# A change to a kernel

A Trainium2 kernel in raw Bass. Each change is traced through the code before it is run; then its result is given, and at the end why.

## The inputs

From the reference program:

~~~python
kernel_name = 'mk_lm_tower_d1_tok_ids256_r4_93c154'
~~~

The reference program's inputs, by name, type and shape:

~~~text
x: int32 [16, 1024]
L0_tok_W1: float32 [64, 128]
L0_tok_b1: float32 [128]
L0_tok_ln_g: float32 [128]
L0_tok_ln_b: float32 [128]
L0_tok_W2: float32 [128, 64]
L0_tok_b2: float32 [64]
L0_ffn_route_id: int32 [64]
L0_ffn_Wi: float32 [128, 64]
L0_ffn_bi: float32 [128]
L0_ffn_Wr: float32 [2, 16, 128, 128]
L0_ffn_br: float32 [2, 16, 128]
L0_ffn_Ws: float32 [2, 1, 128, 128]
L0_ffn_bs: float32 [2, 1, 128]
L0_ffn_Wo: float32 [64, 128]
L0_ffn_bo: float32 [64]
~~~

## The kernel

This version passes the check below. Parts that the changes do not touch are left out, as marked.

~~~python
import math
from contextlib import ExitStack
import concourse.bass as bass
from concourse import mybir
ALU = mybir.AluOpType
ACT = mybir.ActivationFunctionType
AX = mybir.AxisListType
F32 = mybir.dt.float32
F16 = mybir.dt.float16
BF16 = mybir.dt.bfloat16
I32 = mybir.dt.int32
F32R = mybir.dt.float32r
B, T, D, H = 16, 1024, 64, 128
P = 128
NT = T // P
HALF = T // 2
NG = 4
GROUP = T // NG
E = 16
EROW = 2 * H + 2
CHUNK = 4
TABLE_STEPS = 2 + 3 + 4 * (E // CHUNK)
PARTS = 2
ROWS = 2 * PARTS * PARTS
EPS = 1e-5
TINY = 1e-30
PREP_FOLD = 5
GW_STEPS = 1 + 4 + 2 + 2
PREP_VAR = 18
PREP_PARTS = 25
ENTRY = 4 * H + 2
WI_SCALE = 64.0
def tower(nc, x, w1, b1, ln_g, ln_b_col, w2, b2x2, route, wi_t, bi, experts, shared, wo_t, box2, row_mask, out):
    ctx = ExitStack()
    with ctx:
        def sb(name, shape, dt=F32):
            return ctx.enter_context(nc.sbuf_tensor(name, shape, dt))
        def sem(name):
            return ctx.enter_context(nc.semaphore(name))
        def next_place():
            return -(-nc.sbuf_base // 32) * 32
# ... lines 42 to 45 left out
        sb("shared_place", [P, B * T], BF16)
        def at(name, shape, dt, offset):
            return nc.alloc_sbuf_tensor_at(name, shape, dt, offset=shared_at + offset)
        mlp_x = at("mlp_x", [P, B // 2, HALF], F16, 0)
# ... lines 50 to 52 left out
        h2 = at("h2", [P, T], F32, 12 * T)
        h2_hi = at("h2_hi", [P, T], F32R, 16 * T)
        h2_lo = at("h2_lo", [P, T], F32R, 20 * T)
        h3 = at("h3", [P, T], F32, 24 * T)
        ident = sb("ident", [P, P])
# ... lines 58 to 68 left out
        wo_sb = sb("wo_sb", [H, D])
        bo_sb = sb("bo_sb", [P, 1])
        mask_sb = sb("mask_sb", [1, 2 * PARTS, ROWS])
        mask16 = sb("mask16", [1, 2 * PARTS, P], F16)
        shared_sb = sb("shared_sb", [P, 1, EROW])
        table = sb("table", [P, E + 1, ENTRY], F32R)
        route_i = sb("route_i", [1, B * NG], I32)
        route_f = sb("route_f", [1, 3, B * NG])
        route_e = sb("route_e", [1, B * NG], I32)
        x_sb = sb("x_sb", [P, P], I32)
        probs_at = next_place()
        probs = sb("probs", [P, NT, T])
        prep = [probs_at + 4 * 4 * T]
        def early(name, shape, dt=F32):
            place = nc.alloc_sbuf_tensor_at(name, shape, dt, offset=prep[0])
            prep[0] += 4 * math.prod(shape[1:])
            assert prep[0] <= probs_at + 4 * NT * T
            return place
        fold = early("fold", [P, 3, H])
        fold2 = early("fold2", [P, 3, H])
        stat = sb("stat", [P, 12])
        tok_a = early("tok_a", [P, 3, P])
        tok_v = early("tok_v", [P, P])
        tok_y = early("tok_y", [P, 4, P])
        mr = early("mr", [P, 2, P])
        mr_part = early("mr_part", [P, PARTS, 2, P], F16)
        gw = sb("gw", [1, 2, H])
        gw_part = sb("gw_part", [1, PARTS, 2, H], F16)
        mlp_w = sb("mlp_w", [P, H], F16)
        warm = sb("warm", [P, 3])
        h_t = sb("h_t", [P, 2, HALF])
        h_all = sb("h_all", [P, B * NT * D])
        h_sum = sb("h_sum", [P, B * NT])
        xn = sb("xn", [P, 2, NT * D])
        xsq = sb("xsq", [P, NT * D])
        hl = sb("hl", [P, NT, 2 * D], F16)
        hi_lo = sb("hi_lo", [P, 2, T], F16)
        lo_hi = sb("lo_hi", [P, 2, T], F16)
        lnstat = sb("lnstat", [P, 2, 3, NT])
        minus_half = sb("minus_half", [P, NT])
        eps_sb = sb("eps_sb", [P, NT])
        d_inv = sb("d_inv", [P, NT])
        mean = sb("mean", [P, NT])
        denom = sb("denom", [P, 2, NT])
        rdenom = sb("rdenom", [P, NT])
        ctx_t = sb("ctx_t", [P, HALF])
        ctx_n = sb("ctx_n", [P, NT * D])
        yn = sb("yn", [P, NT * D])
        ysq = sb("ysq", [P, NT * D])
        hl2 = sb("hl2", [P, 2, NT * D], F16)
        yn_t = sb("yn_t", [P, 2, HALF], F16)
        y_t = sb("y_t", [P, HALF])
        y_out = sb("y_out", [P, 2, NT * D])
        ps_s = ctx.enter_context(nc.psum_tensor("ps_s", [P, 2, T], F32))
        ps_o = ctx.enter_context(nc.psum_tensor("ps_o", [P, HALF], F32))
        ps_a = ctx.enter_context(nc.psum_tensor("ps_a", [P, HALF], F32))
        ps_b = ctx.enter_context(nc.psum_tensor("ps_b", [P, HALF], F32))
        ps_c = ctx.enter_context(nc.psum_tensor("ps_c", [P, HALF], F32))
        hid = (ps_o, ps_a)
        tps = (ps_b, ps_c)
        staging = stage[:, :].rearrange("p (e r) -> p e r", r=EROW)
        scratch = nc.dram_tensor("mlp_rows", [ROWS, B * T], F16, kind="Internal").ap()
# ... lines 131 to 140 left out
        s_scratch = sem("s_scratch")
        s_rows = sem("s_rows")
        s_route = sem("s_route")
        s_wi = sem("s_wi")
        s_table = sem("s_table")
        s_half = sem("s_half")
        s_hid = sem("s_hid")
        s_gelu = sem("s_gelu")
        s_w2 = sem("s_w2")
        s_ht = [sem(f"s_ht{e}") for e in range(2)]
        s_htt = sem("s_htt")
        s_h = sem("s_h")
        LN = ("sum", "cen", "sq", "ssq", "var", "rstd", "norm", "hi", "lo")
        n1 = {k: sem(f"s_n1_{k}") for k in LN}
        n2 = {k: sem(f"s_n2_{k}") for k in LN[1:]}
        s_turned = sem("s_turned")
        s_hilo = [sem(f"s_hilo{i}") for i in range(2)]
        s_lohi = [sem(f"s_lohi{i}") for i in range(2)]
        s_ynt = sem("s_ynt")
        s_ytn = sem("s_ytn")
        s_score = sem("s_score")
        s_exp = sem("s_exp")
        s_pv = sem("s_pv")
        s_ctx = sem("s_ctx")
        s_ctxt = sem("s_ctxt")
        s_rden = sem("s_rden")
        s_ctxn = sem("s_ctxn")
        s_mean = sem("s_mean")
        s_mid = sem("s_mid")
        s_in = sem("s_in")
        s_h1 = sem("s_h1")
        s_h1_hi = sem("s_h1_hi")
        s_h1_lo = sem("s_h1_lo")
        s_h2_hi = sem("s_h2_hi")
        s_h2_lo = sem("s_h2_lo")
        s_l1 = sem("s_l1")
        s_h2 = sem("s_h2")
        s_l2 = sem("s_l2")
        s_h3 = sem("s_h3")
        s_wo = sem("s_wo")
# ... lines 181 to 186 left out
        def wait(eng, s, n):
            if not isinstance(n, int) or n > 0:
                eng.wait_ge(s, n)
        def pipeline(eng, turn, first, last, turns):
            def whole(i):
                turn(i, i % 2, lambda d: 0 <= i + d < B)
            for i in range(first):
                whole(i)
            with eng.Fori(0, (last + 1 - first) // 2) as pair:
                turn(pair * 2 + first, first % 2, lambda d: True)
                turn(pair * 2 + (first + 1), (first + 1) % 2, lambda d: True)
            for i in range(last + 1, turns):
                whole(i)
        STEPS = B // 2
        MAIN_LOOP = (4, B - 3, B)
        QUADS = 4
        B1, B2, B3 = B - 1, B - 2, B - 3
        Q1, Q2, Q3 = B1 % 2, B2 % 2, B3 % 2
        def rows(quad):
            return slice(quad * P // QUADS, (quad + 1) * P // QUADS)
        def store_rows(eng, copy):
            eng.dma_start(scratch.rearrange("(c n) (p f) -> c p n f", c=PARTS, f=P)[copy],
                          mr_part[:, :, :, :].rearrange("p n k f -> p (n k) f")).then_inc(s_scratch, 16)
        def load_rows(eng, quads):
            eng.wait_ge(s_scratch, 32)
            eng.wait_ge(s_zero, 1)
            for quad in quads:
                tokens = scratch.rearrange("r (u k t) -> k r u t", k=QUADS, t=HALF)
                eng.dma_start(mlp_x[quad * P // QUADS:(quad + 1) * P // QUADS:P // QUADS // ROWS, :, :], tokens[quad]).then_inc(s_rows, 16)
        def tiles(ap):
            return ap.rearrange("p (k d) -> p k d", d=D)
        def halves(ap):
            return ap.rearrange("p (j f d) -> p f j d", f=2, d=D)
        def by_half(ap):
            return ap.rearrange("p (f j d) -> p f j d", f=2, d=D)
        def group_bank(banks, g):
            if len(banks) == NG:
                return banks[g][:, 0:GROUP]
            return banks[g // 2][:, (g % 2) * GROUP:(g % 2 + 1) * GROUP]
        def by_parity(ap):
            return ap[:, :].rearrange("p (j f t) -> p f j t", f=2, t=P)
        def over_d(ap):
            return ap.unsqueeze(2).to_broadcast([P, NT, D])
        def batch(ap, i, n=NT * D):
            return ap[:, bass.ts(i, n)]
        @block.sync
        def _(sp):
# ... lines 234 to 241 left out
            def turned(b, q):
                wait(sp, n1["lo"], b + 1)
                wait(sp, s_score, 8 * (b - 1))
                sp.sem_inc(s_turned, 1)
                sp.dma_start_transpose(hi_lo[:, q, :].rearrange("p (k t) -> p k t", t=P),
                                       hl[:, :, :].rearrange("p k d -> p (k d)")).then_inc(s_hilo[q], 16)
            def swap(b, q):
                sp.wait_ge(s_hilo[q], (b - q) * 8 + 16)
                sp.dma_start(lo_hi[0:D, q, :], hi_lo[D:P, q, :]).then_inc(s_lohi[q], 16)
                sp.dma_start(lo_hi[D:P, q, :], hi_lo[0:D, q, :]).then_inc(s_lohi[q], 16)
            def turned_y(b):
                wait(sp, s_in, 2 * b)
                wait(sp, n2["lo"], b + 1)
                sp.sem_inc(s_turned, 1)
                sp.dma_start_transpose(yn_t[:, :, :].rearrange("p s (j t) -> p (s j) t", t=P),
                                       hl2[:, :, :].rearrange("p s k -> p (s k)")).then_inc(s_ynt, 16)
            def select(b, q):
                wait(sp, s_h3, 4 * (b - 1))
                for g in range(NG):
                    e = sp.value_load(route_e[0:1, bass.ds(b * NG + g, 1)], min_val=0, max_val=E)
                    sp.dma_start(wsel[:, q, g, :].bitcast(F32), table[:, bass.ds(e, 1), :].bitcast(F32))\
                      .then_inc(s_sel[q], 16)
            def store(b, q):
                wait(sp, s_out, b + 1)
                sp.dma_start(out[bass.ds(b, 1), :, :].rearrange("o (k p) d -> p (o k) d", p=P),
                             tiles(y_out[:, q, :])).then_inc(s_store[q], 16)
            for b in range(2):
                turned(b, b)
# ... lines 270 to 295 left out
        def _(pool):
# ... lines 297 to 299 left out
            for m in (ident, ident16):
                pool.affine_select(out=m[:, :], in_=m[:, :], compare_op=ALU.not_equal, fill=1.0, base=0,
                                   pattern=[[-1, P]], channel_multiplier=1).then_inc(s_ident, 1)
            pool.memset(minus_half[:, :], -0.5).then_inc(s_half, 1)
            pool.memset(eps_sb[:, :], EPS).then_inc(s_half, 1)
            pool.memset(d_inv[:, :], 1.0 / D).then_inc(s_half, 1)
            steps = [0]
            def step(ins):
                steps[0] += 1
                ins.then_inc(s_gw, 1)
                pool.wait_ge(s_gw, steps[0])
# ... lines 311 to 316 left out
            for quad in range(QUADS):
                by_row = mask16[:, :, rows(quad)].rearrange("o t (r s) -> o t r s", r=ROWS)[:, :, :, 0]
                step(pool.tensor_copy(by_row, mask_sb[:, :, :]))
            pool.wait_ge(s_prep, PREP_PARTS)
            for n in range(2):
                step(pool.tensor_tensor(gw[:, n, :], fold[0:1, n, :], ln_g_sb[:, :], ALU.mult))
            step(pool.tensor_copy(gw_part[:, 0], gw[:, :, :]))
            step(pool.tensor_tensor(gw_part[:, 1], gw[:, :, :], gw_part[:, 0], ALU.subtract))
            assert steps[0] == GW_STEPS
            def rstd(n, s, b):
                wait(pool, s["ssq"], b + 1)
                wait(pool, s["norm"], b)
                pool.tensor_tensor(lnstat[:, n, 1, :], lnstat[:, n, 0, :], eps_sb[:, :], ALU.add)\
                    .then_inc(s["var"], 1)
                wait(pool, s["var"], b + 1)
                pool.tensor_tensor(lnstat[:, n, 2, :], lnstat[:, n, 1, :], minus_half[:, :], ALU.pow)\
                    .then_inc(s["rstd"], 1)
            def low(s, x_n, x_hi, x_lo, b):
                wait(pool, s["hi"], b + 1)
                pool.tensor_tensor(x_lo, tiles(x_n), x_hi, ALU.subtract).then_inc(s["lo"], 1)
            def low_x(b, q):
                low(n1, xn[:, q, :], hl[:, :, 0:D], hl[:, :, D:2 * D], b)
            def low_y(b):
                low(n2, yn[:, :], tiles(hl2[:, 0, :]), tiles(hl2[:, 1, :]), b)
            def split_h2(b, f):
                h = slice(f * HALF, (f + 1) * HALF)
                wait(pool, s_l2, 2 * b)
                wait(pool, s_h2, 4 * b + 2 * f + 2)
                pool.tensor_copy(h2_hi[:, h], h2[:, h]).then_inc(s_h2_hi, 2)
                wait(pool, s_h2_hi, NG * b + 2 * f + 2)
                pool.tensor_tensor(h2_lo[:, h], h2[:, h], h2_hi[:, h].bitcast(F32), ALU.subtract).then_inc(s_h2_lo, 2)
            def middle(b):
                pool.tensor_tensor(mean[:, :], h_sum[:, bass.ts(b, NT)], d_inv[:, :], ALU.mult).then_inc(s_mean, 1)
                wait(pool, s_mean, b + 1)
                wait(pool, n2["norm"], b + 1)
                pool.tensor_tensor(tiles(batch(h_all, b)), tiles(batch(h_all, b)), over_d(mean[:, :]), ALU.add)\
                    .then_inc(s_mid, 1)
            pool.wait_ge(s_half, 3)
            for b in range(2):
                rstd(0, n1, b)
                low_x(b, b)
            def turn(i, q, has):
                if has(1) and not (isinstance(i, int) and i == 0):
                    low_x(i + 1, 1 - q)
                if has(-1):
                    rstd(1, n2, i - 1)
                    low_y(i - 1)
                if has(2):
                    rstd(0, n1, i + 2)
                if has(-1):
                    middle(i - 1)
            pipeline(pool, turn, *MAIN_LOOP)
            rstd(1, n2, B1)
            middle(B1)
            for f in range(2):
                split_h2(B2, f)
        @block.tensor
        def _(pe):
            def keep_awake(n, bank):
                for _ in range(n):
                    pe.matmul(bank, ident16[:, :], ident16[:, :].unsqueeze(1).to_broadcast([P, HALF // P, P]),
                              start=True, stop=True)
            pe.wait_ge(s_load["w1"], 32)
            pe.wait_ge(s_ones, 1)
            pe.matmul(ps_a[:, 0:H], ones[:, :], w1_sb[:, :], start=True, stop=True).then_inc(s_usum, 1)
            pe.matmul(ps_a[:, H:2 * H], ones[0:1, :], b1_sb[:, :], start=True, stop=True).then_inc(s_usum, 1)
            pe.wait_ge(s_ident, 4)
            keep_awake(36, ps_c[:, :])
            pe.wait_ge(s_gw, GW_STEPS)
            for v in range(2):
                for n in range(PARTS):
                    t = PARTS * v + n
                    m = pe.matmul(ps_b[:, 0:H], mask16[:, t, :], gw_part[:, n, v, :],
                                  start=(t == 0), stop=(t == 2 * PARTS - 1))
            m.then_inc(s_gw_rows, 1)
            keep_awake(14, ps_c[:, :])
            pe.wait_ge(s_gw_rows, 2)
            pe.wait_ge(s_rows, 16 * QUADS)
# ... lines 395 to 438 left out
            def context(i, q, chunks):
                for c in chunks:
                    if c == 0:
                        wait(pe, s_ctx, i)
                    wait(pe, s_exp, 8 * i + c + 1)
                    for f in range(2):
                        m = pe.matmul(ps_o[f * D:(f + 1) * D, :], xn[:, q, c * D:(c + 1) * D],
                                      probs[:, c, f * HALF:(f + 1) * HALF], start=(c == 0), stop=(c == NT - 1))
                    m.then_inc(s_pv, 1)
            def ctx_transposes(b):
                wait(pe, s_ctx, b + 1)
                wait(pe, s_out, b - 2)
                for j in range(NT // 2):
                    m = pe.transpose(ps_c[:, j * P:(j + 1) * P], ctx_t[:, j * P:(j + 1) * P], ident[:, :])
                m.then_inc(s_ctxt, 1)
            def yn_transposes(b, bank):
                wait(pe, n2["norm"], b + 1)
                for j in range(NT // 2):
                    m = pe.transpose(bank[:, j * P:(j + 1) * P], yn[:, j * P:(j + 1) * P], ident[:, :])
                m.then_inc(s_ytn, 1)
            def inner(b):
                if isinstance(b, int) and b == B1:
                    pe.wait_ge(n2["hi"], B)
                else:
                    pe.wait_ge(s_ynt, b * 16 + 16)
                wait(pe, s_h2, 4 * b)
                for n, (t, s) in enumerate(((0, 0), (1, 0), (0, 1))):
                    if n == 2 and isinstance(b, int) and b == B1:
                        pe.wait_ge(n2["lo"], B)
                    for f, bank in enumerate((ps_a, ps_b)):
                        m = pe.matmul(bank[:, :], wi_part[f * D:(f + 1) * D, t, :], yn_t[f * D:(f + 1) * D, s, :],
                                      start=(n == 0), stop=(n == 2))
                        if n == 2:
                            m.then_inc(s_in, 1)
            def layer(b, q, n, hi_there, lo_there, x_hi, x_lo, done, banks):
                per = len(banks) // 2
                for g in range(NG):
                    wait(pe, hi_there, NG * b + g + 1)
                    o = group_bank(banks, g)
                    hi, lo = (x[:, g * GROUP:(g + 1) * GROUP] for x in (x_hi, x_lo))
                    w_hi, w_lo = (wsel[:, q, g, (2 * t + n) * H:(2 * t + n + 1) * H] for t in range(2))
                    if per == 2 and n == 1:
                        wait(pe, s_h2, 4 * b + g + 1)
                    pe.matmul(o, w_hi, hi, start=True, stop=False)
                    pe.matmul(o, w_lo, hi, start=False, stop=False)
                    wait(pe, lo_there, NG * b + g + 1)
                    m = pe.matmul(o, w_hi, lo, start=False, stop=True)
                    if per == 2 or g % 2 == 1:
                        m.then_inc(done, 1)
            def layer1(b, q, banks):
                pe.wait_ge(s_sel[q], (b - q) * 32 + 64)
                layer(b, q, 0, s_h1_hi, s_h1_lo, h1_hi, h1_lo, s_l1, banks)
            def layer2(b, q, banks):
                layer(b, q, 1, s_h2_hi, s_h2_lo, h2_hi, h2_lo, s_l2, banks)
            def outer(b, bank):
                for f in range(2):
                    wait(pe, s_h3, 4 * b + 2 * f + 2)
                    m = pe.matmul(bank[f * D:(f + 1) * D, :], wo_sb[:, :], h3[:, f * HALF:(f + 1) * HALF],
                                  start=True, stop=True)
                m.then_inc(s_wo, 1)
            def y_transposes(b, bank):
                wait(pe, s_y, b + 1)
                for j in range(NT // 2):
                    m = pe.transpose(bank[:, j * P:(j + 1) * P], y_t[:, j * P:(j + 1) * P], ident[:, :])
                m.then_inc(s_ytt, 1)
            EARLY, LATE = range(NT // 2), range(NT // 2, NT)
            def turn(i, q, has):
# ... lines 506 to 529 left out
                if has(-3):
                    y_transposes(i - 3, ps_c)
                if has(-2):
                    wait(pe, s_h3, 4 * (i - 2))
                    layer1(i - 2, q, (ps_a, ps_b))
            pipeline(pe, turn, *MAIN_LOOP)
            bank = [ps_s[:, s, f * HALF:(f + 1) * HALF] for s in range(2) for f in range(2)]
            context(B1, Q1, LATE)
            inner(B2)
            ctx_transposes(B1)
            layer2(B3, Q3, bank[0:2])
            outer(B3, bank[2])
            pe.wait_ge(s_h1, 2 * (B2 + 1))
            layer1(B2, Q2, (ps_a, ps_b))
            y_transposes(B3, bank[3])
            pe.wait_ge(s_ctxn, B)
            keep_awake(1, ps_c[:, :])
            yn_transposes(B1, ps_o)
            keep_awake(3, ps_c[:, :])
            inner(B1)
            keep_awake(4, ps_c[:, :])
            pe.wait_ge(s_h3, 4 * (B3 + 1))
            pe.wait_ge(s_y, B3 + 1)
            pe.wait_ge(s_out, B3 + 1)
            layer1(B1, Q1, bank)
            pe.wait_ge(s_h1, 2 * B)
            layer2(B2, Q2, (ps_a, ps_b))
            layer2(B1, Q1, bank)
            pe.wait_ge(n2["lo"], B)
            outer(B2, ps_o)
            keep_awake(2, ps_c[:, :])
            outer(B1, ps_c)
            y_transposes(B2, ps_a)
            y_transposes(B1, ps_b)
        @block.scalar
        def _(act):
            act.dma_start(x_sb[:, :], x.rearrange("b (q f) -> (b q) f", f=P)).then_inc(s_load["x"], 16)
            act.dma_start(ln_g_sb[:, :], ln_g).then_inc(s_load["rows"], 16)
            act.dma_start(ln_b_sb[:, :], ln_b_col).then_inc(s_load["ln_b"], 16)
            act.dma_start(route_i[:, :], route).then_inc(s_load["route"], 16)
# ... lines 570 to 574 left out
            act.wait_ge(s_half, 2)
            act.activation(warm[:, 2:3], eps_sb[:, 0:1], ACT.Sqrt).then_inc(s_warm, 1)
            act.wait_ge(s_prep, PREP_VAR)
            act.activation(tok_y[:, 0, :], tok_v[:, :], ACT.Sqrt).then_inc(s_root, 1)
            act.activation(warm[:, 0:1], eps_sb[:, 0:1], ACT.Gelu).then_inc(s_warm, 1)
            act.wait_ge(s_prep, PREP_PARTS)
            store_rows(act, 1)
            load_rows(act, (2, 3))
            act.wait_ge(s_gw_rows, 1)
            act.activation(mlp_w[:, :], ps_b[:, 0:H], ACT.Identity).then_inc(s_gw_rows, 1)
            act.wait_ge(s_load["ln_b"], 16)
            act.wait_ge(s_load["w2"], 32)
            def mlp_step(u):
                if u >= 2:
                    b = 2 * (u - 2) + 1
                    wait(act, s_w2, b + 1)
                    wait(act, s_htt, b - 1)
                    act.activation(h_t[:, 1, :], hid[1][:, :], ACT.Identity, bias=b2_sb[:, :]).then_inc(s_ht[1], 1)
                if u < STEPS:
                    for e in range(2):
# ... lines 595 to 603 left out
            def square(s, dst, b):
                wait(act, s["cen"], b + 1)
                wait(act, s["ssq"], b)
                act.activation(dst[:, :], batch(h_all, b), ACT.Square, scale=float(D) ** -0.5).then_inc(s["sq"], 1)
            for u in range(STEPS + 2):
                mlp_step(u)
            act.activation(warm[:, 1:2], eps_sb[:, 0:1], ACT.Exp).then_inc(s_warm, 1)
            act.wait_ge(s_w2, B)
            def exps(i, q, g):
                for c in (2 * g, 2 * g + 1):
                    if c == 0:
                        wait(act, s_rden, i - 1)
                    wait(act, s_score, 8 * i + c + 1)
                    wait(act, s_pv, 8 * (i - 1) + c + 1)
                    act.activation(probs[:, c, :], ps_s[:, c % 2, :], ACT.Exp, scale=float(D) ** -0.5,
                                   accum_out=denom[:, q, c:c + 1]).then_inc(s_exp, 1)
            def inner_relus(b, parities=(0, 1)):
                for f in parities:
                    bank = (ps_a, ps_b)[f]
                    wait(act, s_in, 2 * b + f + 1)
                    wait(act, s_h1_lo, NG * b)
                    act.activation(by_parity(h1)[:, f], bank[:, :].rearrange("p (j t) -> p j t", t=P), ACT.Relu,
                                   bias=bi_sb[:, :], scale=1.0 / WI_SCALE).then_inc(s_h1, 1)
            def relus(b, q, n, dst, src_done, read, per, done, banks):
                for g in range(NG):
                    if len(banks) == NG:
                        wait(act, src_done, 2 * b + g + 1)
                    elif g % 2 == 0:
                        wait(act, src_done, 2 * b + g // 2 + 1)
                    if g == 0:
                        wait(act, read, per * b)
                        act.wait_ge(s_sel[q], (b - q) * 32 + 64)
                    act.activation(dst[:, g * GROUP:(g + 1) * GROUP],
                                   group_bank(banks, g), ACT.Relu,
                                   bias=wsel[:, q, g, 4 * H + n:4 * H + n + 1].bitcast(F32)).then_inc(done, 1)
            def relus1(b, q, banks):
                relus(b, q, 0, h2, s_l1, s_h2_lo, NG, s_h2, banks)
            def relus2(b, q, banks):
                relus(b, q, 1, h3, s_l2, s_wo, 1, s_h3, banks)
            def add_bo(b, bank):
                wait(act, s_wo, b + 1)
                wait(act, s_ytt, b)
                act.activation(y_t[:, :], bank, ACT.Identity, bias=bo_sb[:, :]).then_inc(s_y, 1)
            def turn(i, q, has):
                if has(0):
# ... lines 649 to 655 left out
                if has(-1):
                    square(n2, ysq, i - 1)
                if has(-3):
                    relus2(i - 3, 1 - q, (ps_a, ps_b))
                if has(0):
                    exps(i, q, 2)
                if has(-3):
                    add_bo(i - 3, ps_c[:, :])
                if has(0):
                    exps(i, q, 3)
                if has(-2):
                    relus1(i - 2, q, (ps_a, ps_b))
            pipeline(act, turn, *MAIN_LOOP)
            bank = [ps_s[:, s, f * HALF:(f + 1) * HALF] for s in range(2) for f in range(2)]
            inner_relus(B2)
            square(n2, ysq, B1)
            relus2(B3, Q3, bank[0:2])
            add_bo(B3, bank[2])
            relus1(B2, Q2, (ps_a, ps_b))
            inner_relus(B1, parities=(0,))
            relus1(B1, Q1, bank)
            relus2(B2, Q2, (ps_a, ps_b))
            relus2(B1, Q1, bank)
            add_bo(B2, ps_o[:, :])
            add_bo(B1, ps_c[:, :])
        @block.vector
        def _(dve):
            done = [0]
            def step(ins, chained=True):
                done[0] += 1
                ins.then_inc(s_prep, 1)
                if chained:
                    dve.wait_ge(s_prep, done[0])
            dve.memset(ones[:, :], 1.0).then_inc(s_ones, 1)
            dve.memset(mlp_x[:, :, :], 0.0).then_inc(s_zero, 1)
            dve.wait_ge(s_load["x"], 16)
            step(dve.tensor_scalar(tok_a[:, 0, :], x_sb[:, :], 1.0 / 127.5, -1.0, ALU.mult, ALU.add))
            step(dve.tensor_scalar(tok_a[:, 1, :], tok_a[:, 0, :], -1.0, None, ALU.mult))
            step(dve.tensor_tensor(tok_a[:, 2, :], tok_a[:, 0, :], tok_a[:, 1, :], ALU.max))
            dve.wait_ge(s_usum, 2)
            rows = ps_a[:, 0:2 * H].rearrange("p (v h) -> p v h", h=H)
            step(dve.tensor_reduce(stat[:, 0:2], rows, AX.X, ALU.add))
            step(dve.scalar_tensor_tensor(fold[:, 0:2, :], stat[:, 0:2].unsqueeze(2).to_broadcast([P, 2, H]), -1.0 / H,
                                          rows, ALU.mult, ALU.add))
            assert done[0] == PREP_FOLD, done[0]
            step(dve.tensor_tensor(fold2[:, 0:2, :], fold[:, 0:2, :], fold[:, 0:1, :].to_broadcast([P, 2, H]),
                                   ALU.mult))
            step(dve.tensor_reduce(stat[:, 4:6], fold2[:, 0:2, :], AX.X, ALU.add))
            step(dve.tensor_scalar(stat[:, 6:7], stat[:, 4:5], TINY, None, ALU.max))
# ... lines 705 to 729 left out
            def entry(ins, chained=True):
                made[0] += 1
                ins.then_inc(s_table, 1)
                if chained:
                    dve.wait_ge(s_table, made[0])
# ... lines 735 to 742 left out
            def experts_to_table(n):
                m, e = staging[:, n:n + CHUNK, :], slice(n, n + CHUNK)
                added = shared_sb[:, :, :].to_broadcast([P, CHUNK, EROW])
                entry(dve.tensor_tensor(m, m, added, ALU.add))
                entry(dve.tensor_copy(hi[:, e], m[:, :, 0:2 * H]))
                entry(dve.tensor_tensor(lo[:, e], m[:, :, 0:2 * H], hi[:, e].bitcast(F32), ALU.subtract), chained=False)
                entry(dve.tensor_copy(bias[:, e].bitcast(F32), m[:, :, 2 * H:]), chained=False)
            experts_to_table(0)
            experts_to_table(CHUNK)
            def mlp_step(u):
                if u >= 2:
                    for e in range(2):
                        b = 2 * (u - 2) + e
                        wait(dve, s_htt, b + 1)
                        dve.tensor_copy(by_half(batch(h_all, b)), halves(tps[e][:, :])).then_inc(s_h, 1)
                if 1 <= u <= STEPS:
                    b = 2 * (u - 1)
                    wait(dve, s_w2, b + 1)
                    wait(dve, s_htt, b - 1)
                    dve.tensor_scalar(h_t[:, 0, :], hid[0][:, :], b2_sb[:, :], None, ALU.add).then_inc(s_ht[0], 1)
                if u == 2:
                    dve.wait_ge(s_h, 2)
# ... lines 765 to 769 left out
                    norm_x(0, 0)
                    squares(0, n1, 1, xsq)
                if u == 6:
                    norm_x(1, 1)
            def centre(b):
                x = tiles(batch(h_all, b))
                total = h_sum[:, bass.ts(b, NT)]
                dve.tensor_reduce(total, x, AX.X, ALU.add).then_inc(n1["sum"], 1)
                wait(dve, n1["sum"], b + 1)
                dve.scalar_tensor_tensor(x, over_d(total), -1.0 / D, x, ALU.mult, ALU.add).then_inc(n1["cen"], 1)
            def squares(n, s, b, x_sq):
                wait(dve, s["sq"], b + 1)
                wait(dve, s["var"], b)
                dve.tensor_reduce(lnstat[:, n, 0, :], tiles(x_sq[:, :]), AX.X, ALU.add).then_inc(s["ssq"], 1)
            def norm(n, s, b, x_n):
                wait(dve, s["rstd"], b + 1)
                dve.tensor_tensor(tiles(x_n), tiles(batch(h_all, b)), over_d(lnstat[:, n, 2, :]), ALU.mult)\
                   .then_inc(s["norm"], 1)
                wait(dve, s["norm"], b + 1)
            def norm_x(b, q):
                norm(0, n1, b, xn[:, q, :])
                if not isinstance(b, int) or b >= 1:
                    dve.wait_ge(s_hilo[1 - q], (b - 1 - (1 - q)) * 8 + 16)
                dve.tensor_copy(hl[:, :, 0:D], tiles(xn[:, q, :])).then_inc(n1["hi"], 1)
            def norm_y(b):
                wait(dve, n2["lo"], b)
                norm(1, n2, b, yn[:, :])
                if not isinstance(b, int) or b >= 1:
                    dve.wait_ge(s_ynt, b * 16)
                dve.tensor_copy(hl2[:, 0, :], yn[:, :]).then_inc(n2["hi"], 1)
            dve.wait_ge(s_load["w2"], 32)
            for u in range(STEPS + 2):
                mlp_step(u)
            dve.wait_ge(s_h, B)
            dve.wait_ge(s_load["route"], 16)
            dve.tensor_scalar(route_f[:, 0, :], route_i[:, :], -float(E), None, ALU.add).then_inc(s_route, 1)
            dve.tensor_scalar(route_f[:, 1, :], route_i[:, :], 0.0, None, ALU.is_ge).then_inc(s_route, 1)
            dve.wait_ge(s_route, 2)
            dve.scalar_tensor_tensor(route_f[:, 2, :], route_i[:, :], float(E - 1), route_f[:, 1, :],
                                     ALU.is_le, ALU.mult).then_inc(s_route, 1)
            dve.wait_ge(s_route, 3)
            dve.tensor_tensor(route_f[:, 1, :], route_f[:, 0, :], route_f[:, 2, :], ALU.mult).then_inc(s_route, 1)
            dve.wait_ge(s_route, 4)
            dve.tensor_scalar(route_e[:, :], route_f[:, 1, :], float(E), None, ALU.add).then_inc(s_route, 2)
            dve.wait_ge(s_load["ffn"], 16 * 5)
            dve.tensor_scalar(wi_part[:, 0, :], wi_sb[:, :], WI_SCALE, None, ALU.mult).then_inc(s_wi, 1)
            dve.wait_ge(s_wi, 1)
            dve.scalar_tensor_tensor(wi_part[:, 1, :], wi_sb[:, :], WI_SCALE, wi_part[:, 0, :],
                                     ALU.mult, ALU.subtract).then_inc(s_wi, 2)
            def high(b, g, n, src, hi, there, per, read, done):
                wait(dve, read, 2 * b)
                wait(dve, there, per * b + (g + n) * per // NG)
                h = slice(g * GROUP, (g + n) * GROUP)
                dve.tensor_copy(hi[:, h], src[:, h]).then_inc(done, n)
            def rest(b, g, n, src, hi, lo, hi_done, done):
                h = slice(g * GROUP, (g + n) * GROUP)
                wait(dve, hi_done, NG * b + g + n)
                dve.tensor_tensor(lo[:, h], src[:, h], hi[:, h].bitcast(F32), ALU.subtract).then_inc(done, n)
            def high1(b, g, n):
                wait(dve, s_h1, 2 * b + 2)
                high(b, g, n, h1, h1_hi, s_h1, 2, s_l1, s_h1_hi)
            def low1(b, g, n):
                rest(b, g, n, h1, h1_hi, h1_lo, s_h1_hi, s_h1_lo)
            def high2(b, g, n):
                high(b, g, n, h2, h2_hi, s_h2, 4, s_l2, s_h2_hi)
            def low2(b, g, n):
                rest(b, g, n, h2, h2_hi, h2_lo, s_h2_hi, s_h2_lo)
            def result(b, q, bank):
                wait(dve, s_ytt, b + 1)
                wait(dve, s_mid, b + 1)
                if not isinstance(b, int) or b >= 2:
                    dve.wait_ge(s_store[q], (b - q) * 8)
                dve.tensor_tensor(by_half(y_out[:, q, :]), halves(bank), by_half(batch(h_all, b)), ALU.add)\
                   .then_inc(s_out, 1)
            def ctx_out(b):
                wait(dve, s_pv, 8 * (b + 1))
                wait(dve, s_ctxt, b)
                dve.tensor_copy(ctx_t[:, :], ps_o[:, :]).then_inc(s_ctx, 1)
            def attended(b, q):
                wait(dve, s_exp, 8 * (b + 1))
                dve.reciprocal(rdenom[:, :], denom[:, q, :]).then_inc(s_rden, 1)
                wait(dve, s_rden, b + 1)
                wait(dve, s_ctxt, b + 1)
                rd = rdenom[:, :].rearrange("p (f j) -> p f j", f=2).unsqueeze(3).to_broadcast([P, 2, NT // 2, D])
                dve.tensor_tensor(by_half(ctx_n[:, :]), halves(ps_c[:, :]), rd, ALU.mult).then_inc(s_ctxn, 1)
                wait(dve, s_ctxn, b + 1)
                dve.tensor_tensor(batch(h_all, b), batch(h_all, b), ctx_n[:, :], ALU.add).then_inc(n2["cen"], 1)
            def turn(i, q, has):
                if has(-3):
                    for f in range(2):
                        high2(i - 3, 2 * f, 2)
                        low2(i - 3, 2 * f, 2)
                if has(-4):
                    result(i - 4, q, ps_c[:, :])
                if has(2):
                    centre(i + 2)
                if has(-1):
                    ctx_out(i - 1)
                if has(1) and not (isinstance(i, int) and i == 0):
                    norm_x(i + 1, 1 - q)
                if isinstance(i, int) and i < 2:
                    experts_to_table((2 + i) * CHUNK)
                if isinstance(i, int) and i == 1:
                    assert made[0] == TABLE_STEPS, made[0]
                if has(-1):
                    attended(i - 1, 1 - q)
# ... lines 876 to 878 left out
                if has(-1):
                    squares(1, n2, i - 1, ysq)
                if has(-2):
                    high1(i - 2, 2, 2)
                    low1(i - 2, 2, 2)
                if has(2):
                    squares(0, n1, i + 2, xsq)
                if has(-1):
                    norm_y(i - 1)
            pipeline(dve, turn, *MAIN_LOOP)
            bank = [ps_s[:, s, f * HALF:(f + 1) * HALF] for s in range(2) for f in range(2)]
            for f in range(2):
                high2(B3, 2 * f, 2)
                low2(B3, 2 * f, 2)
            result(B - 4, Q2, ps_c[:, :])
            ctx_out(B1)
            attended(B1, Q1)
            high1(B2, 0, 2)
            squares(1, n2, B1, ysq)
            low1(B2, 0, 2)
            high1(B2, 2, 2)
            low1(B2, 2, 2)
            wait(dve, n2["lo"], B1)
            norm(1, n2, B1, yn[:, :])
            result(B3, Q3, bank[3])
            wait(dve, s_ytn, 1)
            wait(dve, s_in, 2 * B1)
            dve.tensor_copy(yn_t[:, 0, :], ps_o[:, :]).then_inc(n2["hi"], 1)
            wait(dve, n2["hi"], B)
            dve.tensor_tensor(yn_t[:, 1, :], ps_o[:, :], yn_t[:, 0, :], ALU.subtract).then_inc(n2["lo"], 1)
            wait(dve, s_in, 2 * B)
            wait(dve, s_h1_lo, NG * B1)
            dve.tensor_scalar(by_parity(h1)[:, 1], ps_b[:, :].rearrange("p (j t) -> p j t", t=P), 1.0 / WI_SCALE,
                              bi_sb[:, :], ALU.mult, ALU.add).then_inc(s_h1, 1)
            wait(dve, s_h1, 2 * B)
            wait(dve, s_l1, 2 * B1)
            for g in range(NG):
                h = slice(g * GROUP, (g + 1) * GROUP)
                dve.tensor_scalar(h1_hi[:, h], h1[:, h], 0.0, None, ALU.max).then_inc(s_h1_hi, 1)
                wait(dve, s_h1_hi, NG * B1 + g + 1)
                dve.scalar_tensor_tensor(h1_lo[:, h], h1[:, h], 0.0, h1_hi[:, h].bitcast(F32), ALU.max, ALU.subtract)\
                   .then_inc(s_h1_lo, 1)
            for g in range(NG):
                high2(B1, g, 1)
                low2(B1, g, 1)
            result(B2, Q2, ps_a)
            result(B1, Q1, ps_b)
def kernel(x, L0_tok_W1, L0_tok_b1, L0_tok_ln_g, L0_tok_ln_b, L0_tok_W2, L0_tok_b2, L0_ffn_route_id,
           L0_ffn_Wi, L0_ffn_bi, L0_ffn_Wr, L0_ffn_br, L0_ffn_Ws, L0_ffn_bs, L0_ffn_Wo, L0_ffn_bo):
    import numpy as np
    import concourse.bacc as bacc
    from concourse.bass_utils import run_bass_kernel_spmd
    def col(v):
        return np.asarray(v).reshape(-1, 1)
    row_mask = np.zeros((ROWS, 2 * PARTS), np.float32)
    for r in range(ROWS):
        row_mask[r, PARTS * (r % 2) + r // (2 * PARTS)] = 1.0
    wr = np.transpose(np.asarray(L0_ffn_Wr), (3, 1, 0, 2)).reshape(H, E, 2 * H)
    br = np.transpose(np.asarray(L0_ffn_br), (2, 1, 0))
    ws = np.transpose(np.asarray(L0_ffn_Ws)[:, 0], (2, 0, 1)).reshape(H, 2 * H)
    bs = np.transpose(np.asarray(L0_ffn_bs)[:, 0], (1, 0))
    arrays = {
        "x": np.asarray(x),
        "w1": np.asarray(L0_tok_W1),
        "b1": np.asarray(L0_tok_b1).reshape(1, -1),
        "ln_g": np.asarray(L0_tok_ln_g).reshape(1, -1),
        "ln_b_col": col(L0_tok_ln_b),
        "w2": np.asarray(L0_tok_W2),
        "b2x2": col(np.concatenate([L0_tok_b2, L0_tok_b2])),
        "route": np.asarray(L0_ffn_route_id).reshape(1, -1),
        "wi_t": np.asarray(L0_ffn_Wi).T,
        "bi": col(L0_ffn_bi),
        "experts": np.concatenate([wr, br], axis=2),
        "shared": np.concatenate([ws, bs], axis=1),
        "wo_t": np.asarray(L0_ffn_Wo).T,
        "box2": col(np.concatenate([L0_ffn_bo, L0_ffn_bo])),
        "row_mask": row_mask.T.reshape(1, 2 * PARTS, ROWS),
    }
    nc = bacc.Bacc("TRN2", target_bir_lowering=False, num_devices=1)
    given, args = {}, []
    for name, a in arrays.items():
        a = np.ascontiguousarray(a)
        given[f"in_{name}"] = a
        args.append(nc.dram_tensor(f"in_{name}", a.shape, mybir.dt.from_np(a.dtype), kind="ExternalInput").ap())
    args.append(nc.dram_tensor("out_h", (B, T, D), F32, kind="ExternalOutput").ap())
    tower(nc, *args)
    r = run_bass_kernel_spmd(nc, [given], core_ids=[0])
    return r.results[0]["out_h"]
~~~

## The check

Each version is built for the chip and then run in the instruction-level simulator with its race detector on. The run must end, and the outputs must be finite and agree with the reference within bounds. A version can fail by a data race, a semaphore race, a deadlock, NaN or inf, wrong values, a read of memory that it has not written, or a refusal by the build. The simulator fills memory that was never written with NaN and refuses most reads of bytes that still belong to an earlier tile.

## Change 1, to the kernel above

~~~diff
--- before.py
+++ after.py
@@ -78,6 +78,8 @@
         x_sb = sb("x_sb", [P, P], I32)
         probs_at = next_place()
         probs = sb("probs", [P, NT, T])
+        h2_hi_end = nc.alloc_sbuf_tensor_at("h2_hi_end", [P, T], F32R, offset=probs_at)
+        h2_lo_end = nc.alloc_sbuf_tensor_at("h2_lo_end", [P, T], F32R, offset=probs_at + 4 * T)
         prep = [probs_at + 4 * 4 * T]
         def early(name, shape, dt=F32):
             place = nc.alloc_sbuf_tensor_at(name, shape, dt, offset=prep[0])
@@ -104,7 +106,7 @@
         hl = sb("hl", [P, NT, 2 * D], F16)
         hi_lo = sb("hi_lo", [P, 2, T], F16)
         lo_hi = sb("lo_hi", [P, 2, T], F16)
-        lnstat = sb("lnstat", [P, 2, 3, NT])
+        lnstat = sb("lnstat", [P, 2, 2, NT])
         minus_half = sb("minus_half", [P, NT])
         eps_sb = sb("eps_sb", [P, NT])
         d_inv = sb("d_inv", [P, NT])
@@ -150,7 +152,7 @@
         s_ht = [sem(f"s_ht{e}") for e in range(2)]
         s_htt = sem("s_htt")
         s_h = sem("s_h")
-        LN = ("sum", "cen", "sq", "ssq", "var", "rstd", "norm", "hi", "lo")
+        LN = ("sum", "cen", "sq", "ssq", "rstd", "norm", "hi", "lo")
         n1 = {k: sem(f"s_n1_{k}") for k in LN}
         n2 = {k: sem(f"s_n2_{k}") for k in LN[1:]}
         s_turned = sem("s_turned")
@@ -326,11 +328,8 @@
             def rstd(n, s, b):
                 wait(pool, s["ssq"], b + 1)
                 wait(pool, s["norm"], b)
-                pool.tensor_tensor(lnstat[:, n, 1, :], lnstat[:, n, 0, :], eps_sb[:, :], ALU.add)\
-                    .then_inc(s["var"], 1)
-                wait(pool, s["var"], b + 1)
-                pool.tensor_tensor(lnstat[:, n, 2, :], lnstat[:, n, 1, :], minus_half[:, :], ALU.pow)\
-                    .then_inc(s["rstd"], 1)
+                pool.scalar_tensor_tensor(lnstat[:, n, 1, :], lnstat[:, n, 0, :], EPS, minus_half[:, :],
+                                          ALU.add, ALU.pow).then_inc(s["rstd"], 1)
             def low(s, x_n, x_hi, x_lo, b):
                 wait(pool, s["hi"], b + 1)
                 pool.tensor_tensor(x_lo, tiles(x_n), x_hi, ALU.subtract).then_inc(s["lo"], 1)
@@ -338,18 +337,10 @@
                 low(n1, xn[:, q, :], hl[:, :, 0:D], hl[:, :, D:2 * D], b)
             def low_y(b):
                 low(n2, yn[:, :], tiles(hl2[:, 0, :]), tiles(hl2[:, 1, :]), b)
-            def split_h2(b, f):
-                h = slice(f * HALF, (f + 1) * HALF)
-                wait(pool, s_l2, 2 * b)
-                wait(pool, s_h2, 4 * b + 2 * f + 2)
-                pool.tensor_copy(h2_hi[:, h], h2[:, h]).then_inc(s_h2_hi, 2)
-                wait(pool, s_h2_hi, NG * b + 2 * f + 2)
-                pool.tensor_tensor(h2_lo[:, h], h2[:, h], h2_hi[:, h].bitcast(F32), ALU.subtract).then_inc(s_h2_lo, 2)
-            def middle(b):
+            def middle(b, x_m):
                 pool.tensor_tensor(mean[:, :], h_sum[:, bass.ts(b, NT)], d_inv[:, :], ALU.mult).then_inc(s_mean, 1)
                 wait(pool, s_mean, b + 1)
-                wait(pool, n2["norm"], b + 1)
-                pool.tensor_tensor(tiles(batch(h_all, b)), tiles(batch(h_all, b)), over_d(mean[:, :]), ALU.add)\
+                pool.tensor_tensor(tiles(x_m), tiles(batch(h_all, b)), over_d(mean[:, :]), ALU.add)\
                     .then_inc(s_mid, 1)
             pool.wait_ge(s_half, 3)
             for b in range(2):
@@ -364,12 +355,21 @@
                 if has(2):
                     rstd(0, n1, i + 2)
                 if has(-1):
-                    middle(i - 1)
+                    wait(pool, n2["norm"], i)
+                    middle(i - 1, batch(h_all, i - 1))
             pipeline(pool, turn, *MAIN_LOOP)
+            wait(pool, n2["cen"], B)
+            middle(B1, xn[:, Q1, :])
             rstd(1, n2, B1)
-            middle(B1)
-            for f in range(2):
-                split_h2(B2, f)
+            wait(pool, s_l2, 2 * B2)
+            wait(pool, s_h2, 4 * B2 + 2)
+            pool.tensor_copy(h2_hi[:, 0:HALF], h2[:, 0:HALF]).then_inc(s_h2_hi, 2)
+            wait(pool, s_h2_hi, NG * B2 + 2)
+            pool.tensor_tensor(h2_lo[:, 0:HALF], h2[:, 0:HALF], h2_hi[:, 0:HALF].bitcast(F32), ALU.subtract)\
+                .then_inc(s_h2_lo, 2)
+            wait(pool, s_h2_hi, NG * B2 + 4)
+            pool.tensor_tensor(h2_lo[:, HALF:T], h2[:, HALF:T], h2_hi[:, HALF:T].bitcast(F32), ALU.subtract)\
+                .then_inc(s_h2_lo, 2)
         @block.tensor
         def _(pe):
             def keep_awake(n, bank):
@@ -477,6 +477,8 @@
                     o = group_bank(banks, g)
                     hi, lo = (x[:, g * GROUP:(g + 1) * GROUP] for x in (x_hi, x_lo))
                     w_hi, w_lo = (wsel[:, q, g, (2 * t + n) * H:(2 * t + n + 1) * H] for t in range(2))
+                    if per == 2:
+                        keep_awake(1, ps_c[:, :])
                     if per == 2 and n == 1:
                         wait(pe, s_h2, 4 * b + g + 1)
                     pe.matmul(o, w_hi, hi, start=True, stop=False)
@@ -554,7 +556,7 @@
             layer1(B1, Q1, bank)
             pe.wait_ge(s_h1, 2 * B)
             layer2(B2, Q2, (ps_a, ps_b))
-            layer2(B1, Q1, bank)
+            layer(B1, Q1, 1, s_h2_hi, s_h2_lo, h2_hi_end, h2_lo_end, s_l2, bank)
             pe.wait_ge(n2["lo"], B)
             outer(B2, ps_o)
             keep_awake(2, ps_c[:, :])
@@ -672,6 +674,9 @@
             relus2(B3, Q3, bank[0:2])
             add_bo(B3, bank[2])
             relus1(B2, Q2, (ps_a, ps_b))
+            wait(act, s_h2, 4 * B2 + 4)
+            wait(act, s_h2_hi, NG * B2 + 2)
+            act.activation(h2_hi[:, HALF:T], h2[:, HALF:T], ACT.Identity).then_inc(s_h2_hi, 2)
             inner_relus(B1, parities=(0,))
             relus1(B1, Q1, bank)
             relus2(B2, Q2, (ps_a, ps_b))
@@ -779,11 +784,11 @@
                 dve.scalar_tensor_tensor(x, over_d(total), -1.0 / D, x, ALU.mult, ALU.add).then_inc(n1["cen"], 1)
             def squares(n, s, b, x_sq):
                 wait(dve, s["sq"], b + 1)
-                wait(dve, s["var"], b)
+                wait(dve, s["rstd"], b)
                 dve.tensor_reduce(lnstat[:, n, 0, :], tiles(x_sq[:, :]), AX.X, ALU.add).then_inc(s["ssq"], 1)
             def norm(n, s, b, x_n):
                 wait(dve, s["rstd"], b + 1)
-                dve.tensor_tensor(tiles(x_n), tiles(batch(h_all, b)), over_d(lnstat[:, n, 2, :]), ALU.mult)\
+                dve.tensor_tensor(tiles(x_n), tiles(batch(h_all, b)), over_d(lnstat[:, n, 1, :]), ALU.mult)\
                    .then_inc(s["norm"], 1)
                 wait(dve, s["norm"], b + 1)
             def norm_x(b, q):
@@ -834,12 +839,12 @@
                 high(b, g, n, h2, h2_hi, s_h2, 4, s_l2, s_h2_hi)
             def low2(b, g, n):
                 rest(b, g, n, h2, h2_hi, h2_lo, s_h2_hi, s_h2_lo)
-            def result(b, q, bank):
+            def result(b, q, bank, x_m):
                 wait(dve, s_ytt, b + 1)
                 wait(dve, s_mid, b + 1)
                 if not isinstance(b, int) or b >= 2:
                     dve.wait_ge(s_store[q], (b - q) * 8)
-                dve.tensor_tensor(by_half(y_out[:, q, :]), halves(bank), by_half(batch(h_all, b)), ALU.add)\
+                dve.tensor_tensor(by_half(y_out[:, q, :]), halves(bank), by_half(x_m), ALU.add)\
                    .then_inc(s_out, 1)
             def ctx_out(b):
                 wait(dve, s_pv, 8 * (b + 1))
@@ -860,7 +865,7 @@
                         high2(i - 3, 2 * f, 2)
                         low2(i - 3, 2 * f, 2)
                 if has(-4):
-                    result(i - 4, q, ps_c[:, :])
+                    result(i - 4, q, ps_c[:, :], batch(h_all, i - 4))
                 if has(2):
                     centre(i + 2)
                 if has(-1):
@@ -890,7 +895,7 @@
             for f in range(2):
                 high2(B3, 2 * f, 2)
                 low2(B3, 2 * f, 2)
-            result(B - 4, Q2, ps_c[:, :])
+            result(B - 4, Q2, ps_c[:, :], batch(h_all, B - 4))
             ctx_out(B1)
             attended(B1, Q1)
             high1(B2, 0, 2)
@@ -900,12 +905,12 @@
             low1(B2, 2, 2)
             wait(dve, n2["lo"], B1)
             norm(1, n2, B1, yn[:, :])
-            result(B3, Q3, bank[3])
             wait(dve, s_ytn, 1)
             wait(dve, s_in, 2 * B1)
             dve.tensor_copy(yn_t[:, 0, :], ps_o[:, :]).then_inc(n2["hi"], 1)
             wait(dve, n2["hi"], B)
             dve.tensor_tensor(yn_t[:, 1, :], ps_o[:, :], yn_t[:, 0, :], ALU.subtract).then_inc(n2["lo"], 1)
+            result(B3, Q3, bank[3], batch(h_all, B3))
             wait(dve, s_in, 2 * B)
             wait(dve, s_h1_lo, NG * B1)
             dve.tensor_scalar(by_parity(h1)[:, 1], ps_b[:, :].rearrange("p (j t) -> p j t", t=P), 1.0 / WI_SCALE,
@@ -919,10 +924,16 @@
                 dve.scalar_tensor_tensor(h1_lo[:, h], h1[:, h], 0.0, h1_hi[:, h].bitcast(F32), ALU.max, ALU.subtract)\
                    .then_inc(s_h1_lo, 1)
             for g in range(NG):
-                high2(B1, g, 1)
-                low2(B1, g, 1)
-            result(B2, Q2, ps_a)
-            result(B1, Q1, ps_b)
+                h = slice(g * GROUP, (g + 1) * GROUP)
+                wait(dve, s_h2, NG * B1 + g + 1)
+                wait(dve, s_h2_hi, NG * B1 + g)
+                dve.tensor_copy(h2_hi_end[:, h], h2[:, h]).then_inc(s_h2_hi, 1)
+                wait(dve, s_h2_hi, NG * B1 + g + 1)
+                wait(dve, s_h2_lo, NG * B1 + g)
+                dve.tensor_tensor(h2_lo_end[:, h], h2[:, h], h2_hi_end[:, h].bitcast(F32), ALU.subtract)\
+                   .then_inc(s_h2_lo, 1)
+            result(B2, Q2, ps_a, batch(h_all, B2))
+            result(B1, Q1, ps_b, xn[:, Q1, :])
 def kernel(x, L0_tok_W1, L0_tok_b1, L0_tok_ln_g, L0_tok_ln_b, L0_tok_W2, L0_tok_b2, L0_ffn_route_id,
            L0_ffn_Wi, L0_ffn_bi, L0_ffn_Wr, L0_ffn_br, L0_ffn_Ws, L0_ffn_bs, L0_ffn_Wo, L0_ffn_bo):
     import numpy as np
~~~

### Trace

1. Hunks in order.
 - `h2_hi_end`, `h2_lo_end` are F32R `[P, T]` at `probs_at` and `probs_at + 4*T`.
 - `lnstat` goes from 3 rows to 2, and semaphore `var` goes from n1 and n2.
 - Pool `rstd` becomes one `scalar_tensor_tensor`.
 - `split_h2` goes. `middle(b, x_m)` loses its inner norm wait; the turn waits instead. In the tail `middle(B1)` writes `xn[:, Q1, :]` after `n2["cen"]`, before `rstd(1, n2, B1)`.
 - Pool tail: hi and lo of the first half of h2 for B2, lo of the second half. Act does hi of the second half.
 - PE: `keep_awake(1, ps_c)` per group where `per == 2`; the last layer reads the `_end` buffers.
 - DVE: `squares` waits on `rstd`, `norm` reads row 1, `result` takes `x_m`, `result(B3)` moves later, and the last h2 split writes the `_end` buffers.
 - Numbers: B=16, B1=15, B2=14, B3=13, Q1=1, NG=4, T=1024.

2. Does the fused `rstd` compute the same value? Old: (ssq+eps) into row 1, then pow -0.5 into row 2. New: (row 0 + EPS) pow `minus_half`, into row 1. It equals the old value, since `eps_sb` was memset to EPS. All operands are F32 `[P, 8]` in SBUF, so the rule that GpSimd cannot touch PSUM is not met. Pow on Pool was already in use. The Trainium skill does not list this opcode for GpSimd; it remains a small build risk.

3. lnstat hazards. Row 1: `wait(pool, s["norm"], b)` holds the write until norm b-1 has read it; `norm` waits `s["rstd"], b + 1`. Row 0: `squares` waits `s["rstd"], b`, so the rstd of b-1 has read it. For b=0 the wait is skipped; for b=1, rstd(0) needs only ssq 1 and norm 0, which the first squares supplies, so no cycle. For b=15, rstd(14) needs norm 14, from batch 13, already issued by DVE. The row index is 1 at both writer and reader, inside size 2. `minus_half` is covered by `pool.wait_ge(s_half, 3)`. No printed line still names `var`; parts of mlp_step, scores and turn are left out.

4. `middle` in the turn: `wait(pool, n2["norm"], i)` is the old b+1 with b=i-1, placed before the mean write. DVE's `norm_y(i-1)` supplies it, and `low_y(i-1)` already waited on the later `hi`. The h_all write still follows norm's read.

5. Tail `middle(B1, xn[:, 1, :])`: could someone still read xn slot 1? Readers are context(15) on PE, the `hi` copy on DVE and `low_x(15)` on Pool. `n2["cen"]` reaches 16 in `attended(B1)`, which waits `s_ctxt` 16. That follows `ctx_out(B1)`, which waits `s_pv` 128, so all eight chunks of context(15) are done. `low_x` waits for `hi` and is itself earlier on Pool over the same partitions per core; its result also fed the scores behind those probabilities. No norm_x(16) follows.
 Its h_all input is the result of that same `cen` increment; square and norm for B1 only read h_all, which makes dropping the norm wait sound. `mean`: the previous `middle` read it on the same Pool cores and partitions, earlier in order; the new value is guarded by `s_mean` 16.
 `result(B1, Q1, ps_b, xn[:, Q1, :])` waits `s_mid` 16. The shape `[P, 512]` splits under `by_half` as h_all did.

6. B2's split, s_h2_hi. Base 56 from `high2(B3)`. Pool waits `s_l2` 28 and `s_h2` 58, copies columns 0:512, count 58. Act waits `s_h2` 60, `s_h2_hi` 58, writes 512:1024, count 60. Does Act overwrite a half PE still reads for B3? Its wait for 58 is met only by Pool's increment, which sits behind `s_l2` 28, the end of layer2(13). This closes the WAR.
 Pool's second lo waits 60 and reads what Act wrote. PE layer2(14) asks 57, 58, 59, 60 for hi and the same for lo; steps of 2 give whole halves, so each matches its columns. The two lo instructions increment from one FIFO engine, in order. Old `h2_lo` reads also lie behind `s_l2` 28.

7. Act's Identity: SBUF F32 to F32R, no PSUM output; Identity without bias is already used for `mlp_w`. Lo is taken from the stored hi, so any rounding of hi is compensated.

8. Deadlock through Act's new wait? Act needs Pool's first copy; Pool needs `n2["cen"]` 16, ssq 16, then `s_l2` 28 and `s_h2` 58. `cen` needs ctx_transposes(15), early in the PE tail, whose `s_out` 13 comes from `result(B - 4)`, before attended. ssq 16 needs `square(n2, ysq, B1)`, earlier on Act; `s_l2` 28 needs layer2(13), and `s_h2` 58 relus1(14), both earlier. None depends on inner_relus(B1) behind the wait.

9. Then relus1(15) overwrites h2: it waits `s_h2_lo` 60, which means both Pool lo instructions finished; Act's own read precedes it, and Pool's hi read precedes its lo. The condition holds for both halves.

10. The `_end` buffers cover probs bytes 0..8191 of the row, chunks 0 and 1; `early` starts at 16384, so prep buffers do not overlap. DVE's first write waits `s_h2` 61, hence relus1(15), `s_l1` 31, layer1(15) on PE. The skill's TensorE page says matmuls complete in program order, so context(15) is finished with probs. Act's exps writes were consumed by that context. DVE produces F32R hi, then lo, for every column before PE reads it: PE waits 61+g on both semaphores.
 Could DVE's increments meet layer2(14)'s waits? DVE starts only after `s_h2_lo` is 60, already beyond those. The dropped `s_l2` 30 wait protected h2_hi, which is no longer written.

11. `keep_awake` in `per == 2` layers writes ps_c. Last readers: `result(B-4)` and `attended(B1)`; PE waits `s_ctxn` 16 before the first tail keep_awake, covering both in DVE order. The next use is `outer(B1, ps_c)` later on PE, with start=True, then add_bo after `s_wo`. Accumulation groups are in ps_s banks, a different bank, so no has_written bit is lost.

12. Moved `result(B3)`: could PE wait for what now stands before it? The yn_t copies need `s_ytn` 1 and `s_in` 30: yn_transposes(B1) and inner(B2), both before PE's `wait_ge(s_out, 14)`. inner(B1) needs `hi` and `lo` 16, now issued before result. bank[3] is not overwritten until layer1(B1), behind `s_out` 14. No cycle.

13. PE's layer(15, n=1) still waits `s_h2` 61+g before reusing bank g. relus2(15) waits `s_l2` 31 to 34; layer2(14) supplies 30 and the four groups the rest. Counts agree.

14. Weighing: the riskiest new access is the write of `h2_hi_end` over probs, closed by `s_h2` 61 through layer1(15); next is xn reuse, closed by `n2["cen"]` 16. No fault was found; the residue is the Pool opcode of step 2 and unseen lines. The forecast is that the version passes.

Verdict before the run: it passes the check (chance of passing: 84 in 100).

### Result

The version was refused by the build.

~~~text
ValueError: I-833: Engine Pool is invalid for TensorScalarPtr instruction. Must be DVE. A scalar_tensor_tensor runs only on the Vector engine (DVE), and the compiler refuses the program. Use nc.vector.scalar_tensor_tensor
  line 975, in kernel: tower(nc, *args)
  line 297, in tower: @block.gpsimd
  line 347, in _: rstd(0, n1, b)
  line 331, in rstd: pool.scalar_tensor_tensor(lnstat[:, n, 1, :], lnstat[:, n, 0, :], EPS, minus_half[:, :],
~~~

## Trying a fix

I-833 refuses the `pool.scalar_tensor_tensor` at line 331 in `rstd`, reached first from `rstd(0, n1, b)` at line 347: that instruction, built as TensorScalarPtr, runs only on DVE. The change set it off by fusing two Pool `tensor_tensor` calls into one. Step 2 left the opcode as a small build risk. The refusal concerns engine and instruction, not shape or value, and would meet the `n2` calls too; every other printed `scalar_tensor_tensor` is on `dve`.

A repair has to compute (row 0 + EPS) to the power -0.5 with instructions Pool accepts. The old add and pow are proven there, and row 1 can hold the sum and then the root, so `lnstat` keeps two rows. The second reads the first's output, so `var` returns to order them. Moving the work to DVE would move the stage as well.

~~~diff
--- before.py
+++ after.py
@@ -153,5 +153,5 @@
         s_htt = sem("s_htt")
         s_h = sem("s_h")
-        LN = ("sum", "cen", "sq", "ssq", "rstd", "norm", "hi", "lo")
+        LN = ("sum", "cen", "sq", "ssq", "var", "rstd", "norm", "hi", "lo")
         n1 = {k: sem(f"s_n1_{k}") for k in LN}
         n2 = {k: sem(f"s_n2_{k}") for k in LN[1:]}
@@ -329,6 +329,9 @@
                 wait(pool, s["ssq"], b + 1)
                 wait(pool, s["norm"], b)
-                pool.scalar_tensor_tensor(lnstat[:, n, 1, :], lnstat[:, n, 0, :], EPS, minus_half[:, :],
-                                          ALU.add, ALU.pow).then_inc(s["rstd"], 1)
+                pool.tensor_tensor(lnstat[:, n, 1, :], lnstat[:, n, 0, :], eps_sb[:, :], ALU.add)\
+                    .then_inc(s["var"], 1)
+                wait(pool, s["var"], b + 1)
+                pool.tensor_tensor(lnstat[:, n, 1, :], lnstat[:, n, 1, :], minus_half[:, :], ALU.pow)\
+                    .then_inc(s["rstd"], 1)
             def low(s, x_n, x_hi, x_lo, b):
                 wait(pool, s["hi"], b + 1)
~~~

Both Pool instructions are of the kind the first kernel already used. The wait for norm b holds row 1 until its last reader is done, the wait on `var` orders sum before root, and `norm` waits for `rstd`, so it never takes the bare sum. `squares` waits for `rstd`, which comes after the read of row 0. Two semaphores return, the number the first kernel held. The main risk is a second fault in the untested tail or in left-out lines. Chance of passing: 84 in 100.

The patched version failed with a data race.

~~~text
RaceCondition: Single-core race (core 0)
WRITE(mean) without proper synchronization with prior op READ(mean) which is Pool instruction #146, but this WRITE is only synchronized with Pool instructions through #145.
Prior Instruction I-1007 :  PL TensorTensor wait:S[s_mean]>=15 out=[dt.float32@h_all_set+7168:[[8192, 128], [1, 512]]] in=[dt.float32@h_all_set+7168:[[8192, 128], [1, 512]], dt.float32@mean_set:[[8, 128], [1, 8], [0, 64]]] op=AluOpType.add  update:S[s_mid]++1
Current Instruction I-1009 :  PL TensorTensor wait:S[s_n2_cen]>=16 out=[dt.float32@mean_set:[[8, 128], [1, 8]]] in=[dt.float32@h_sum_set+120:[[128, 128], [1, 8]], dt.float32@d_inv_set:[[8, 128], [1, 8]]] op=AluOpType.mult  update:S[s_mean]++1
~~~

### A second try, on top of the first

The build refusal is gone; the run now shows a race that it hid, in change 1's Pool tail. I-1007, Pool #146, is the add of `middle(B2, ...)`: it waits for `s_mean` 15, reads `mean` and increments `s_mid`. I-1009 is the multiply of `middle(B1, xn[:, Q1, :])`, which rewrites `mean` after only `n2["cen"]` 16. Pool is known finished through #145, no further.

In the first kernel `rstd(1, n2, B1)` stood between the two, and its wait on `var` covered the older add; the change put `middle(B1)` first. Step 5 leaned on Pool's program order. The repair can wait for the add itself: `s_mid` reaches 15 with it. Putting `middle` back behind `rstd` would undo the move. In the loop `rstd` still stands between two `middle` calls.

~~~diff
--- before.py
+++ after.py
@@ -363,4 +363,5 @@
             pipeline(pool, turn, *MAIN_LOOP)
             wait(pool, n2["cen"], B)
+            wait(pool, s_mid, B1)
             middle(B1, xn[:, Q1, :])
             rstd(1, n2, B1)
~~~

`s_mid` gets one increment per `middle`, so 15 means that the adds for batches 0 to 14 are finished, the last reader of `mean` among them. All of these stand earlier on Pool and need nothing behind the new wait, so no cycle arises, and no count that another engine waits for changes. The rest of the tail is still unproven: the reuse of `xn`, the buffers over `probs` and the split of h2 over two engines. Chance of passing: 83 in 100.

The patched version passed the check.

The run confirms that two `tensor_tensor` calls with `var`, and the wait for `s_mid` 15, pass the check; the patched version was not run on a chip. The patch cures both faults for the check. It gives up the one-instruction `rstd` and the removal of `var`, but keeps `lnstat` at two rows and `middle(B1, xn[:, Q1, :])` before `rstd`. No run tested the other tail hunks alone. By the Trainium skill's GPSIMD page, each Q7 core begins a Pool instruction once it has finished its own share of the one before; both instructions of the race start at partition 0 and cover all 128 partitions, so the wait for `s_mid` 15 is shown to be needed by the check only.

## Why change 1 failed

For the refusal the rule is the builder's: a `scalar_tensor_tensor` runs only on the Vector engine. Operand shapes and memories are not what is refused. Before the change Pool used two `tensor_tensor` calls with a wait on `var` between them.

For the race the rule is the check's: a later Pool instruction may overwrite what an earlier one reads only after a wait or an explicit drain that shows the earlier one finished. In the tail the `var` wait inside `rstd(1, n2, B1)` had supplied it. Change 1 moved `middle(B1, xn[:, Q1, :])` ahead of that call, so bringing `var` back did not bring this order back.

On a chip. The build refuses this version, so no program exists and nothing reaches a chip.

The trace in hindsight. Step 2 met the deciding call, left it as "a small build risk" and moved on. Its comfort was "Pow on Pool was already in use", but that pow was an `ALU` operand of `pool.tensor_tensor`. An ALU operation being accepted in one instruction does not show that another instruction exists on that engine. Checking memory and dtype did not answer the engine question.

The printed kernel gave the hint: every printed `scalar_tensor_tensor` before change 1 is issued by `dve`, while the printed Pool compute calls are `memset`, `affine_select`, `tensor_copy` and `tensor_tensor`. That pattern does not prove the rule, but it made this the one added instruction without a printed precedent on its engine.

Step 5 fell short too. For `mean` it took "the same Pool cores and partitions, earlier in order" as enough, and its `s_mean` 16 orders only the new value against its reader, not the old reader against the new write. The check asks for a wait there, and the patched version supplies one. Step 14 then ranked buffer reuse above the opcode and left `mean` out. The semaphore totals of steps 6 and 13 recount correctly.

To carry over. When a change puts another kind of instruction on an engine, as the fusion of two Pool `tensor_tensor` calls does here, check that the instruction itself is allowed on that engine: by the builder's message, `scalar_tensor_tensor` is for the Vector engine only, even if its ALU operations already run on Pool in another instruction. When a change removes a wait or moves a call ahead of one, check what else that wait had ordered.
